# A change to a kernel

A Trainium2 kernel in raw Bass. Each change is traced through the code before it is run; then its result is given, and at the end why.

## The kernel

This version passes the check below. Parts that the changes do not touch are left out, as marked.

~~~python
# ... lines 1 to 6 stand in the diff
BF16 = mybir.dt.bfloat16
ALU = mybir.AluOpType
ACT = mybir.ActivationFunctionType
AX = mybir.AxisListType
B, S, D = 16, 128, 256
TOK = B * S
KT = D // 128
CH = 512
NCH = TOK // CH
BC = CH // S
NH, QLR, KVLR, DR, DN, DV = 32, 192, 64, 64, 128, 128
QR2 = QLR - 128
HG = 4
NG = NH // HG
# ... lines 21 to 24 left out
FF = E * FE + FS
FT = -(-FF // 128)
NR = E + 1
NEG = -1e38
SEG = S + 1
# ... lines 30 to 42 stand in the diff
MW_SLOTS = (6, 7, 8, 10)
WO_SLOTS = (2, 3)
PIECE = 2 * FF // 4
PIECES = ([("d", 0, a, 4, 128) for a in range(0, FT - 1, 4)] + [("d", 0, FT - 1, 1, FF - 128 * (FT - 1))]
          + [("gu", k, a, PIECE, 128) for k in range(KT) for a in range(0, 2 * FF, PIECE)])
EARLY = len([q for q in PIECES if q[0] == "d"])
STAGES = 3
def fw(f):
    return min(128, FF - 128 * f)
class Linked:
    def __init__(self, eng, sem):
        self.eng, self.sem, self.base, self.made = eng, sem, 0, 0
    def start(self, base):
        self.base, self.made = base, 0
    def link(self, result):
        result.then_inc(self.sem, 1)
        self.made += 1
        self.eng.wait_ge(self.sem, self.base + self.made)
def decoder_program(nc, xT_d, ctx_d, td_d, tf_d, qaw_d, qaln_d, kvw_d, kvln_d, head_d, wr_d,
                    wgu_d, wd_d, rope_d, mask_d, ident_d, low_d, sel_d, out_d):
    stack = ExitStack()
    with stack:
        def sem(name):
            return stack.enter_context(nc.semaphore(name))
        def sb(ctx, name, shape, dt=F32):
            return ctx.enter_context(nc.sbuf_tensor(name, shape, dt))
        x = sb(stack, "x", [128, KT, TOK])
# ... lines 70 to 77 left out
        xw = sb(stack, "xw", [128, KT, WT])
        sqw = sb(stack, "sqw", [128, KT, WT])
# ... lines 80 to 85 left out
        qq, e1, e2 = (sb(stack, n, [128, SEGS, S]) for n in ("qq", "e1", "e2"))
# ... lines 87 to 93 left out
        att = ExitStack()
# ... lines 95 to 100 left out
        qn1h = sb(att, "qn1h", [128, TOK], F32R)
        qn1l = sb(att, "qn1l", [128, TOK], F32R)
        qn2 = sb(att, "qn2", [128, TOK], F32R)
        ka = sb(att, "ka", [128, TOK])
        ckv = sb(att, "ckv", [128, B, KVLR + 1])
        raw_m = sb(att, "raw_m", [128, HG, MCOL])
        raw_v = sb(att, "raw_v", [128, HG, VCOL])
        mwh = sb(att, "mwh", [128, HG, 2, 128], F32R)
        mwl = sb(att, "mwl", [128, HG, 2, 128], F32R)
# ... lines 110 to 121 left out
        qaw = sb(att, "qaw", [128, KT, 128 + 2 * QR2])
# ... lines 123 to 133 left out
        ffn = ExitStack()
        wguh = sb(ffn, "wguh", [128, KT, 2 * FF], F32R)
        wgul = sb(ffn, "wgul", [128, KT, 2 * FF], F32R)
        sel = sb(ffn, "sel", [2 * NR, FT * 128], F32R)
# ... lines 138 to 140 left out
        staging = ExitStack()
        selraw = sb(staging, "selraw", [2 * NR, FT * 128])
# ... lines 143 to 147 left out
        wdh = sb(ffn, "wdh", [128, FT, D], F32R)
        wdl = sb(ffn, "wdl", [128, FT, D], F32R)
        stage = sb(ffn, "stage", [128, STAGES, PIECE])
        ffn.close()
        x_in = [sem(f"x_in{t}") for t in range(NCH)]
        ident_in, w_in, const_in, raw_m_in, raw_v_in, v_in, sel_in, out_done = (sem(n) for n in (
            "ident_in", "w_in", "const_in", "raw_m_in", "raw_v_in", "v_in", "sel_in", "out_done"))
        stage_in = [sem(f"stage_in{i}") for i in range(STAGES)]
        const_set = sem("const_set")
        cast_set = sem("cast_set")
        (pmean_done, pxc_done, psq_done, pvar_done, pstat_set, prinv_set, lvar_done, lstat_set, lrinv_set, pr_done, pxn_done, qproj_done, kproj_done,
         qsquares_set, ksquares_set, raw_set, qr_done, qn_set, kr_done, ckn_set, keys_set, ckvT_done, ckv_set) = (
            sem(n) for n in ("pmean_done", "pxc_done", "psq_done", "pvar_done", "pstat_set", "prinv_set",
                             "lvar_done", "lstat_set", "lrinv_set", "pr_done",
                             "pxn_done", "qproj_done", "kproj_done", "qsquares_set", "ksquares_set", "raw_set",
                             "qr_done", "qn_set", "kr_done", "ckn_set", "keys_set", "ckvT_done", "ckv_set"))
        prep_chain = sem("prep_chain")
        mw_done, mwh_set, mwl_set, rot_set, wo_done, woh_set, wol_set = (sem(n) for n in (
            "mw_done", "mwh_set", "mwl_set", "rot_set", "wo_done", "woh_set", "wol_set"))
        qp_done, qs_set, qu_set, qcos_set, q_set = (sem(n) for n in (
            "qp_done", "qs_set", "qu_set", "qcos_set", "q_set"))
        s_done, max_done, p_done, pT_done, pT_set, pv_done, o_done, oT_done, oTh_set, oTl_set = (
            sem(n) for n in ("s_done", "max_done", "p_done", "pT_done", "pT_set", "pv_done",
                             "o_done", "oT_done", "oTh_set", "oTl_set"))
        rsum_set, y_done, y_added = sem("rsum_set"), sem("y_done"), sem("y_added")
        piece_h, sel_set = sem("piece_h"), sem("sel_set")
        piece_l = [sem("piece_l0"), sem("piece_l1")]
        decay_exp, wkv_ready = sem("decay_exp"), sem("wkv_ready")
        mean_done, xc_done, sq_done, var_done, stat_set, rinv_set, r_done, xn_done = (sem(n) for n in (
            "mean_done", "xc_done", "sq_done", "var_done", "stat_set", "rinv_set", "r_done", "xn_done"))
        (kp_set, ww_set, pp_set, qmax_set, d1_set, d2_set, d3_set, d4_set, e1b_set, e2b_set, e1_set, e2_set, g_set, states_set, e2v_set,
         e1a_set, n_set, wkv_done) = (
            sem(n) for n in ("kp_set", "ww_set", "pp_set", "qmax_set", "d1_set", "d2_set", "d3_set", "d4_set", "e1b_set", "e2b_set", "e1_set",
                             "e2_set", "g_set", "states_set", "e2v_set", "e1a_set", "n_set", "wkv_done"))
        hh_set, hl_set, logit_done, lmax_set, lexp_set, cw_set, cT_done, cT_set = (sem(n) for n in (
            "hh_set", "hl_set", "logit_done", "lmax_set", "lexp_set", "cw_set", "cT_done", "cT_set"))
        primed = (gate_done, up_done, share_done, silu_done, mix_done, prod_done, acth_set, actl_set,
# ... lines 185 to 191 stand in the diff
        WO_BANK, MW_BANK = Y_BANK, Y_BANK + 1
        G_BANK, U_BANK, C_BANK, Z_BANK, W_BANK = 0, 2, 4, 5, 7
        def bank(i):
            return ps[:, i, :]
        def toks(t):
            return bass.ds(t * CH, CH)
        def f32(ap):
            return ap.bitcast(F32)
# ... lines 200 to 203 left out
        def wtoks(w):
            return bass.ds(w * WT, WT)
        def held(w):
            return bass.ds((w % (2 * WAVES)) * WT, WT)
        def over_k(ap):
            return ap.unsqueeze(1).to_broadcast([ap.shape[0], KT, ap.shape[-1]])
        def now(eng, s, value):
            if not (isinstance(value, int) and value <= 0):
                eng.wait_ge(s, value)
        def over_groups(eng, body):
            body(0, True, False)
            with eng.Fori(1, NG - 1) as gi:
                body(gi, False, False)
            body(NG - 1, False, True)
        NORM_COLS, LATENT_COLS = slice(0, BC), slice(BC, 3 * BC)
        def wave_part(c, step):
            return WAVES * (c + 1) + step // PARTS, step % PARTS
# ... lines 221 to 224 left out
        def rotated(j):
            return raw_m[:, j, MCOL - 2 * DR:].rearrange("p (a c) -> p a c", a=2)
# ... lines 227 to 238 left out
        def _(sp):
            sp.dma_start(x[:, :, toks(0)], xT_d[:, :, toks(0)]).then_inc(x_in[0], 16)
            sp.dma_start(ident[:, :], ident_d).then_inc(ident_in, 16)
            for dst, src in ((qaw[:, :, :], qaw_d), (kvw[:, :, :], kvw_d), (lnw[:, 0:2], qaln_d),
                             (lnw[0:KVLR, 2:3], kvln_d), (rope[:, :, :], rope_d)):
                sp.dma_start(dst, src).then_inc(w_in, 16)
            for t in range(1, NCH):
                sp.dma_start(x[:, :, toks(t)], xT_d[:, :, toks(t)]).then_inc(x_in[t], 16)
            for dst, src in ((maskf[:, :], mask_d), (td[:, :], td_d),
                             (tf[:, :], tf_d), (wr[:, :, :], wr_d),
                             (low[:, :, :], low_d)):
                sp.dma_start(dst, src).then_inc(const_in, 16)
            def load_m(gi):
                sp.dma_start(raw_m[:, :, :].rearrange("p a b -> p (a b)"),
                             head_d[bass.ds(gi, 1), :, 0:HG * MCOL].rearrange("a p n -> (a p) n")
                             ).then_inc(raw_m_in, 16)
# ... lines 255 to 260 left out
            with sp.Fori(1, NG) as gi:
                sp.wait_ge(mw_done, gi * HG)
# ... lines 263 to 270 left out
            def load_piece(n):
# ... lines 272 to 275 left out
                if kind == "gu":
                    src, dst = wgu_d[128 * k:128 * k + 128, a:a + w], stage[:, n % STAGES, 0:w]
                else:
                    src = wd_d[128 * a:128 * a + rows * w, :].rearrange("(f p) n -> p f n", p=rows)
                    dst = stage[0:rows, n % STAGES, 0:w * D].rearrange("p (f n) -> p f n", n=D)
                sp.dma_start(dst, src).then_inc(stage_in[n % STAGES], 16)
            for n in range(EARLY + STAGES):
                load_piece(n)
            for w in range(1, WAVES):
                sp.wait_ge(wkv_done, w)
                load_v_wave(w)
            sp.wait_ge(y_added, KT * NG * NCH)
# ... lines 288 to 290 left out
            with sp.Fori(0, NCH - 1) as c:
                for i in range(WAVES):
                    w = WAVES * (c + 1) + i
# ... lines 294 to 301 left out
        def _(pool):
# ... lines 303 to 321 left out
            def rot_parts(head, j):
                pool.wait_ge(mwh_set, head + 1)
                pool.tensor_tensor(mwl[:, j, :, KVLR:], rotated(j), f32(mwh[:, j, :, KVLR:]), ALU.subtract
                                   ).then_inc(rot_set, 1)
            def times_sine(job):
                pool.wait_ge(qs_set, job + 1)
                now(pool, q_set, job)
# ... lines 329 to 334 left out
            def inverse_deviation(w, i):
                pool.wait_ge(stat_set, 2 * w + i + 1)
                pool.tensor_tensor(rinv[:, :], stat[:, :], power[:, 0:WB], ALU.pow).then_inc(rinv_set, 1)
            def pool_part(w, part):
                if part in (1, 12):
                    inverse_deviation(w, part // 12)
                elif part == 3:
                    before, after = pp[:, :, 0:S], pp[:, :, 1:]
                    pool.wait_ge(pp_set, w + 1)
                    pool.tensor_tensor(e1b[:, :, 1:], before, after, ALU.subtract).then_inc(d1_set, 1)
                    pool.tensor_tensor(e2b[:, :, 1:], kp[:, :, 1:], after, ALU.subtract).then_inc(d2_set, 1)
                elif part == 6:
# ... lines 347 to 353 stand in the diff
                elif part == 8:
                    pool.wait_ge(e1_set, w + 1)
                    pool.wait_ge(states_set, w + 1)
                    pool.tensor_tensor(g[:, :, 1:], e1[:, :, :], aa[:, :, 0:S], ALU.mult).then_inc(e1a_set, 1)
                elif part == 9:
                    pool.wait_ge(e1a_set, w + 1)
                    pool.tensor_tensor(g[:, :, 1:], g[:, :, 1:], v[:, :, :], ALU.add).then_inc(n_set, 1)
                elif part == 14:
                    pool.wait_ge(hh_set, w + 1)
                    pool.tensor_tensor(hl[:, :, held(w)], xw[:, :, :], f32(hh[:, :, held(w)]), ALU.subtract
                                       ).then_inc(hl_set, 1)
            def low_piece(n):
                raw, hi, lo = piece(n)
                pool.wait_ge(piece_h, n + 1)
                pool.tensor_tensor(lo, raw, f32(hi), ALU.subtract).then_inc(piece_l[0], 1)
            def pool_group(gi, first, last):
                for k in range(QUADS):
# ... lines 371 to 375 left out
                    if last:
                        if k < EARLY:
                            low_piece(k)
                        for part in QUAD_PARTS.get(k, ()):
                            pool_part(0, part)
            over_groups(pool, pool_group)
            for n, (w, part) in enumerate(BETWEEN):
                pool_part(w, part)
                if EARLY + n < len(PIECES) and not by_dve(EARLY + n):
                    low_piece(EARLY + n)
            def pool_chunk(c, waves):
                for f in range(FT):
# ... lines 388 to 403 stand in the diff
                dve.tensor_tensor(xc[:, t % 2, :, :], x[:, :, toks(t)], over_k(bank(NORM_BANK)), ALU.subtract
                                  ).then_inc(pxc_done, 1)
            def query_latent(t):
                dve.wait_ge(raw_set, t + 1)
# ... lines 408 to 413 left out
                dve.tensor_tensor(qn1l[:, toks(t)], pt1[:, :], f32(qn1h[:, toks(t)]), ALU.subtract)
                low_rows = qn2[QR2:, toks(t)]
                link(dve.tensor_tensor(low_rows, pt2[QR2:, :], f32(low_rows), ALU.subtract))
                dve.sem_inc(qn_set, 1)
            def key_latent(t):
                dve.wait_ge(kr_done, t + 1)
                now(dve, ckvT_done, t)
# ... lines 421 to 429 left out
            def statistic(src, cols, ready, done, t):
                dve.wait_ge(ready, t + 1)
                dve.tensor_tensor(pstat[:, cols], src[:, cols], epsr[:, cols], ALU.add).then_inc(done, 1)
# ... lines 433 to 436 left out
                                  ).then_inc(pxn_done, 1)
            center_chunk(0)
            norm_chunk(0)
# ... lines 440 to 445 stand in the diff
                    norm_chunk(u + 1)
                if u:
                    query_latent(u - 1)
# ... lines 449 to 455 left out
            dve.memset(wdec[:, :, 0:1], NEG)
            dve.memset(kp[:, :, 0:1], NEG)
            dve.memset(e1b[:, :, 0:1], 0.0)
# ... lines 459 to 469 stand in the diff
                                  ).then_inc(wol_set, 1)
            def take_query(job, m):
                par = m // HG % 2
                dve.wait_ge(qs_set, job + 1)
                now(dve, s_done, HG * (m // HG) - HG + job - m)
# ... lines 475 to 481 left out
            def negative_max(n, m):
                dve.wait_ge(s_done, n + 1)
                now(dve, p_done, n - 1)
# ... lines 485 to 487 left out
            def normalise(n):
# ... lines 489 to 492 left out
                now(dve, oT_done, n)
# ... lines 494 to 496 left out
            def outputs_low(n, m):
                par, b = m // BC % 2, m % BC
                dve.wait_ge(oTh_set, n + 1)
                dve.tensor_tensor(oTl[:, par, :, b * S:b * S + S],
                                  bank(OT_BANK)[:, 0:NP * S].rearrange("p (a s) -> p a s", a=NP),
                                  f32(oTh[:, par, :, b * S:b * S + S]), ALU.subtract).then_inc(oTl_set, 1)
            def add_outputs(it, c):
                for m in range(KT):
# ... lines 505 to 512 stand in the diff
            negative_max(0, 0)
            wave = Linked(dve, wave_chain)
            def flat(a):
                return a[:, :, :].rearrange("p a b -> p (a b)")
            def ktile(a, k):
                return a[:, WB * k:WB * (k + 1), :]
            def over_e(ap):
                return ap.unsqueeze(2).to_broadcast([128, WB, E])
            def center(w, i):
                now(dve, hl_set, w)
                dve.wait_ge(mean_done, 2 * w + i + 1)
                dve.tensor_tensor(xw[:, :, :], x[:, :, wtoks(w)], over_k(bank(W_BANK)[:, 0:WT]), ALU.subtract
                                  ).then_inc(xc_done, 1)
            def variance(w, i):
                dve.wait_ge(var_done, 2 * w + i + 1)
                dve.tensor_scalar(stat[:, :], bank(W_BANK)[:, 0:WB], LN_EPS, None, ALU.add).then_inc(stat_set, 1)
            def running_maximum(w):
                dve.wait_ge(r_done, 2 * w + 1)
                for k in range(KT):
                    last = dve.tensor_tensor(ktile(kp, k)[:, :, 1:], by_b(xw[:, k, :]), by_b(bank(W_BANK)[:, 0:WT]),
# ... lines 533 to 536 left out
            def output_maximum(w):
                dve.wait_ge(ww_set, w + 1)
                dve.wait_ge(pp_set, w + 1)
                dve.tensor_tensor(qq[:, :, :], e2[:, :, :], pp[:, :, 0:S], ALU.max).then_inc(qmax_set, 1)
                dve.wait_ge(qmax_set, w + 1)
                dve.tensor_tensor(e1[:, :, :], pp[:, :, 0:S], qq[:, :, :], ALU.subtract).then_inc(d3_set, 1)
# ... lines 543 to 549 left out
            def denominator(w):
                dve.wait_ge(e1_set, w + 1)
                dve.wait_ge(e2_set, w + 1)
                wave.link(dve.tensor_tensor(qq[:, :, :], e1[:, :, :], bb[:, :, 0:S], ALU.mult))
                wave.link(dve.tensor_tensor(qq[:, :, :], qq[:, :, :], e2[:, :, :], ALU.add))
            def add_wkv(w):
                dve.wait_ge(n_set, w + 1)
                wave.link(dve.tensor_tensor(e1[:, :, :], g[:, :, 1:], qq[:, :, :], ALU.mult))
                for k in range(KT):
                    xs = by_b(x[:, k, wtoks(w)])
                    last = dve.tensor_tensor(xs, xs, ktile(e1, k), ALU.add)
                last.then_inc(wkv_done, 1)
            def logits(w):
# ... lines 563 to 566 left out
                dve.tensor_tensor(pr[:, :, :], lg[:, :, 0:E], over_e(rt[:, 0, :]), ALU.subtract).then_inc(lmax_set, 1)
            def choose(w):
# ... lines 569 to 584 left out
                dve.tensor_tensor(cwp[:, :, NR:], cw[:, :, :], f32(cwp[:, :, 0:NR]), ALU.subtract).then_inc(cw_set, 1)
            def dve_part(w, part):
                if part == 0:
                    wave.start(LINKS * w)
                if part in (0, 11):
                    center(w, part // 11)
                elif part in (1, 12):
                    variance(w, part // 12)
                elif part == 2:
                    running_maximum(w)
                elif part == 3:
                    output_maximum(w)
                elif part == 4:
                    dve.tensor_tensor(e2[:, :, :], e2[:, :, :], qq[:, :, :], ALU.subtract).then_inc(d4_set, 1)
# ... lines 599 to 608 stand in the diff
                elif part == 13:
                    dve.wait_ge(r_done, 2 * w + 2)
                    dve.tensor_tensor(xw[:, :, :], xw[:, :, :], over_k(bank(W_BANK)[:, 0:WT]), ALU.mult
                                      ).then_inc(xn_done, 1)
                elif part == 14:
                    logits(w)
                elif part == 15:
                    choose(w)
                    assert wave.made == LINKS, wave.made
            def dve_group(gi, first, last):
                for k in range(QUADS):
# ... lines 620 to 636 left out
                    if k in MW_SLOTS and not last:
                        j = MW_SLOTS.index(k)
                        mw_low(HG * gi + HG + j, j)
                    if last:
                        for part in QUAD_PARTS.get(k, ()):
                            dve_part(0, part)
            over_groups(dve, dve_group)
            normalise(NG * QUADS - 1)
            outputs_low(NG * QUADS - 1, QUADS - 1)
            add_outputs(NG * NCH - 1, NCH - 1)
            def low_piece(n):
                raw, hi, lo = piece(n)
                dve.wait_ge(piece_h, n + 1)
                dve.tensor_tensor(lo, raw, f32(hi), ALU.subtract).then_inc(piece_l[1], 1)
            for n, (w, part) in enumerate(BETWEEN):
                dve_part(w, part)
# ... lines 653 to 656 left out
            def dve_chunk(c, waves):
                for f in range(FT):
                    w, n, free = fw(f), FT * c + f + 1, FT * c + max(f - 1, 0) + 1
                    part = act_t[0:w, f % 2, :]
                    if waves:
                        dve_part(*wave_part(c, 2 * f))
                    dve.wait_ge(up_done, n + 1)
                    dve.wait_ge(silu_done, n + 1)
# ... lines 665 to 675 stand in the diff
                                      ).then_inc(z_added, 1)
# ... lines 677 to 682 stand in the diff
                act.activation(sq[:, :, :], xc[:, t % 2, :, :], ACT.Square).then_inc(psq_done, 1)
            square_chunk(0)
# ... lines 685 to 690 stand in the diff
                    now(act, lvar_done, u)
                    act.wait_ge(qproj_done, u + 1)
                    act.activation(sqp[:, 0:2, :], ps[:, P_BANK:P_BANK + 2, :], ACT.Square).then_inc(qsquares_set, 1)
                    act.activation(raw[:, u % 2, 0:2, :], ps[:, P_BANK:P_BANK + 2, :], ACT.Copy)
                if u >= 2:
                    t = u - 2
                    act.wait_ge(ckvT_done, t + 1)
                    act.activation(ckv[:, BC * t:BC * (t + 1), 0:KVLR],
                                   bank(RQ_BANK)[:, 0:BC * KVLR].rearrange("p (b c) -> p b c", c=KVLR), ACT.Copy
                                   ).then_inc(ckv_set, 1)
                if u < NCH:
                    act.wait_ge(kproj_done, u + 1)
                    act.activation(sqp[:, 2, :], bank(P_BANK + 2), ACT.Square).then_inc(ksquares_set, 1)
                    act.activation(raw[:, u % 2, 2:4, :], ps[:, P_BANK + 2:P_BANK + 4, :], ACT.Copy
                                   ).then_inc(raw_set, 1)
            act.wait_ge(ident_in, 16)
            act.wait_ge(const_in, 16 * 5)
# ... lines 708 to 719 stand in the diff
                act.activation(woh[:, j, :], bank(WO_BANK)[:, 0:D], ACT.Copy).then_inc(woh_set, 1)
            def exponentials(n, m):
                act.wait_ge(max_done, n + 1)
                now(act, pT_done, n - 1)
# ... lines 724 to 727 left out
            def probs_out(n):
                act.wait_ge(pT_done, n + 1)
                now(act, pv_done, n)
                act.activation(pT[:, :, :].rearrange("p h q -> p (h q)"), bank(PT_BANK), ACT.Copy
                               ).then_inc(pT_set, 1)
            def outputs_high(n, m, it):
                par, b = m // BC % 2, m % BC
                act.wait_ge(oT_done, n + 1)
                now(act, y_done, KT * (it - 1))
                act.activation(oTh[:, par, :, b * S:b * S + S],
                               bank(OT_BANK)[:, 0:NP * S].rearrange("p (a s) -> p a s", a=NP), ACT.Copy
                               ).then_inc(oTh_set, 1)
            def swap_halves(job):
                half = DR // 2
                act.wait_ge(qp_done, job + 1)
# ... lines 743 to 750 stand in the diff
            def square(w, i):
                act.wait_ge(xc_done, 2 * w + i + 1)
                act.activation(sqw[:, :, :], xw[:, :, :], ACT.Square).then_inc(sq_done, 1)
            def exp_of(a, ready, done, w):
                act.wait_ge(ready, w + 1)
                act.activation(a, a, ACT.Exp).then_inc(done, 1)
            def act_part(w, part):
                if part in (0, 11):
                    square(w, part // 11)
                elif part == 3:
                    act.wait_ge(kp_set, w + 1)
                    for k in range(KT):
                        rows = slice(WB * k, WB * (k + 1))
                        last = act.activation(e2[:, rows, :], kp[:, rows, 1:], ACT.Identity, bias=tf[:, k:k + 1])
                    last.then_inc(ww_set, 1)
                elif part == 5:
                    act.wait_ge(d1_set, w + 1)
                    for k in range(KT):
                        a = e1b[:, WB * k:WB * (k + 1), 1:]
                        last = act.activation(a, a, ACT.Exp, bias=td[:, k:k + 1])
                    last.then_inc(e1b_set, 1)
                    exp_of(e2b[:, :, 1:], d2_set, e2b_set, w)
                    exp_of(e1[:, :, :], d3_set, e1_set, w)
                    exp_of(e2[:, :, :], d4_set, e2_set, w)
                elif part == 13:
                    act.wait_ge(xn_done, w + 1)
                    act.activation(hh[:, :, held(w)], xw[:, :, :], ACT.Copy).then_inc(hh_set, 1)
                elif part == 14:
                    act.wait_ge(lmax_set, w + 1)
                    act.activation(pr[:, :, :], pr[:, :, :], ACT.Exp)
                    act.activation(lg[:, :, E], lg[:, :, E], ACT.Exp, scale=-1.0).then_inc(lexp_set, 1)
                elif part == 16:
                    act.wait_ge(cT_done, w + 1)
                    act.activation(cT[:, held(w)], bank(W_BANK)[0:2 * NR, 0:WT], ACT.Copy).then_inc(cT_set, 1)
            def high_piece(n):
                raw, hi, _ = piece(n)
                act.wait_ge(stage_in[n % STAGES], 16 * (n // STAGES + 1))
                act.activation(hi, raw, ACT.Copy).then_inc(piece_h, 1)
            def act_group(gi, first, last):
                for k in range(QUADS):
# ... lines 791 to 801 left out
                    if k in MW_SLOTS and not last:
                        j = MW_SLOTS.index(k)
                        mw_high(HG * gi + HG + j, j, QUADS * gi + QUADS - HG + j + 1)
                    if last:
                        if k < EARLY:
                            high_piece(k)
                        for part in QUAD_PARTS.get(k, ()):
                            act_part(0, part)
            act.wait_ge(wkv_ready, 1)
            over_groups(act, act_group)
            outputs_high(NG * QUADS - 1, QUADS - 1, NG * NCH - 1)
            for n, (w, part) in enumerate(BETWEEN):
                act_part(w, part)
                if EARLY + n < len(PIECES):
                    if n == 0:
                        act.wait_ge(y_added, KT * NG * NCH)
                    high_piece(EARLY + n)
            def act_chunk(c, waves):
                for f in range(FT):
                    w, n, free = fw(f), FT * c + f + 1, FT * c + max(f - 1, 0) + 1
                    act.wait_ge(gate_done, n + 1)
                    act.wait_ge(mix_done, free)
# ... lines 824 to 834 stand in the diff
            def mm(out, lhsT, rhs, start, stop, **kw):
                return pe.matmul(out, lhsT, rhs, start=start, stop=stop, **kw)
            def mm3(out, wh, wl, rh, rl, start=True, stop=True):
                mm(out, wh, rh, start, False)
                mm(out, wh, rl, False, False)
                return mm(out, wl, rh, False, stop)
            def mean_of(out, src):
# ... lines 842 to 847 stand in the diff
                mean_of(bank(NORM_BANK), lambda k: x[:, k, toks(t)]).then_inc(pmean_done, 1)
            def mean_squares(out, b, parts):
                for i, (src, w) in enumerate(parts):
                    last = mm(out[:, b:b + 1], src[:, b * S:(b + 1) * S], w, i == 0, i == len(parts) - 1)
# ... lines 852 to 857 left out
            def latent_squares(t):
                now(pe, lstat_set, t)
# ... lines 860 to 862 left out
                for b in range(BC):
                    mean_squares(out, b, [(sqp[:, 0, :], meanl_w[:, 0:1]), (sqp[0:QR2, 1, :], meanl_w[0:QR2, 0:1])])
                    last = mean_squares(out[:, BC:], b, [(sqp[0:KVLR, 2, :], meanl_w[0:KVLR, 1:2])])
                last.then_inc(lvar_done, 1)
            def spread_chunk(out, col):
                for b in range(BC):
                    last = mm(out[:, b * S:(b + 1) * S], prinv[:, col + b:col + b + 1].to_broadcast([128, 128]),
                              ident[:, :], True, True)
                return last
            def project(u, weights, i):
                for j in range(2):
                    for k in range(KT):
                        last = mm(bank(P_BANK + i + j), weights[:, k, 128 * j:128 * (j + 1)], xc[:, u % 2, k, :],
# ... lines 876 to 882 left out
            variances_chunk(0)
            pe.wait_ge(ident_in, 16)
            spread_norm(0)
            pe.wait_ge(w_in, 16 * 5)
# ... lines 887 to 892 stand in the diff
                    project(u, qaw, 0).then_inc(qproj_done, 1)
                if u >= 2:
                    t = u - 2
                    pe.wait_ge(ckn_set, t + 1)
# ... lines 897 to 905 left out
                if 0 < u <= NCH:
                    pe.wait_ge(lrinv_set, u)
                    now(pe, ckv_set, u - 1)
                    spread_chunk(bank(RQ_BANK), BC).then_inc(qr_done, 1)
                    now(pe, ckn_set, u - 1)
                    spread_chunk(bank(RK_BANK), 2 * BC).then_inc(kr_done, 1)
                if u + 1 < NCH:
# ... lines 913 to 927 stand in the diff
                now(pe, y_added, KT * projected)
                for a in range(2):
                    last = mm(bank(WO_BANK)[a * KVLR:(a + 1) * KVLR, 0:D], raw_v[:, 2 * j + a, 0:KVLR],
                              raw_v[:, 2 * j + a, KVLR:], True, True)
                last.then_inc(wo_done, 1)
            def queries(job, m, gi):
                c, j = m // HG % NCH, m % HG
                pe.wait_ge(mwl_set, HG * gi + j + 1)
                pe.wait_ge(rot_set, HG * gi + j + 1)
                now(pe, qcos_set, job)
                out = bank(Q_BANK)
                mm3(out, mwh[:, j, 0, :], mwl[:, j, 0, :], qn1h[:, toks(c)], qn1l[:, toks(c)], True, False)
                mm(out, mwh[:, j, 1, :], qn2[:, toks(c)], False, False)
                mm(out, mwl[0:QR2, j, 1, :], qn2[0:QR2, toks(c)], False, True).then_inc(qp_done, 1)
            def scores(n, m, jobs):
                par, b = m // BC % 2, m % BC
                key = bass.ds((m % QUADS) * S, S)
                now(pe, p_done, n - 1)
                pe.wait_ge(q_set, jobs)
                out = bank(S_BANK + m % 2)
                mm(out, identb[:, :], maskb[:, :].unsqueeze(1).to_broadcast([128, HG, S]), True, True)
                for j in range(HG):
                    part = out[:, j * S:(j + 1) * S]
                    last = mm(part, qa[:, par, j, b * S:(b + 1) * S], ka[:, key], False, True,
                              skip_group_check=True)
                last.then_inc(s_done, 1)
            def transpose_probs(n, m):
                pe.wait_ge(p_done, n + 1)
                now(pe, pT_set, n)
# ... lines 957 to 959 left out
            def weigh_values(n, m):
                pe.wait_ge(pT_set, n + 1)
                now(pe, o_done, n)
                for j in range(HG):
                    last = mm(bank(PV_BANK)[:, j * (KVLR + 1):(j + 1) * (KVLR + 1)], pT[:, j, :],
                              ckv[:, m % QUADS, :], True, True)
                last.then_inc(pv_done, 1)
            def transpose_outputs(n):
                pe.wait_ge(o_done, n + 1)
                now(pe, oTl_set, n)
# ... lines 970 to 973 left out
            def project_outputs(it, par, gi, heads, wave_read=None, wave_count=0):
                pe.wait_ge(oTl_set, BC * (it + 1))
                pe.wait_ge(wol_set, NP * (gi + 1))
                pe.wait_ge(mwl_set, heads)
                for m in range(KT):
                    now(pe, y_added, KT * (it - 1) + m + 1)
                    if wave_read is not None and m == W_BANK - Y_BANK:
                        pe.wait_ge(wave_read, wave_count)
                    cols = slice(128 * m, 128 * (m + 1))
                    for a in range(NP):
                        last = mm3(bank(Y_BANK + m), woh[:, a, cols], wol[:, a, cols], oTh[:, par, a, :],
                                   oTl[:, par, a, :], a == 0, a == NP - 1)
                    last.then_inc(y_done, 1)
            pe.wait_ge(ckv_set, NCH)
# ... lines 988 to 995 stand in the diff
            def variances(w, i):
                pe.wait_ge(sq_done, 2 * w + i + 1)
                for b in range(WB):
                    for k in range(KT):
                        last = mm(bank(W_BANK)[:, b:b + 1], sqw[:, k, b * S:(b + 1) * S], mean_w[:, 0:1],
                                  k == 0, k == KT - 1)
                last.then_inc(var_done, 1)
            def spread(w, i):
                pe.wait_ge(rinv_set, 2 * w + i + 1)
                for b in range(WB):
                    last = mm(bank(W_BANK)[:, b * S:(b + 1) * S], rinv[:, b:b + 1].to_broadcast([128, 128]),
                              ident[:, :], True, True)
                last.then_inc(r_done, 1)
            def pe_part(w, part):
                if part in (0, 11):
                    if part == 0:
                        now(pe, cT_set, w)
                        if isinstance(w, int) and w == 0:
                            pe.wait_ge(y_added, KT * (NG - 1) * NCH + KT)
                    else:
                        pe.wait_ge(wkv_done, w + 1)
                    mean_of(bank(W_BANK)[:, 0:WT], lambda k: x[:, k, wtoks(w)]).then_inc(mean_done, 1)
                elif part in (1, 12):
                    variances(w, part // 12)
                elif part in (2, 13):
                    spread(w, part // 13)
                elif part == 14:
                    pe.wait_ge(xn_done, w + 1)
                    for b in range(WB):
                        for k in range(KT):
                            last = mm(bank(W_BANK)[:, b * NR:(b + 1) * NR], xw[:, k, b * S:(b + 1) * S], wr[:, k, :],
                                      k == 0, k == KT - 1)
                    last.then_inc(logit_done, 1)
                elif part == 16:
# ... lines 1030 to 1034 left out
            def pe_group(gi, first, last):
                for k in range(QUADS):
# ... lines 1037 to 1042 left out
                    if k % BC == 1 and (k > 1 or not first):
# ... lines 1044 to 1046 left out
                        project_outputs(it, (k // BC + 1) % 2, gi if k > 1 else gi - 1, HG * (gi + 1) + absorbed, *in_use)
# ... lines 1048 to 1050 left out
                    projected = NCH * gi + (k - 1) // BC
                    if k in WO_SLOTS:
                        j = WO_SLOTS.index(k)
                        absorb_outputs(NP * gi + j, j, gi, projected)
                    if k in MW_SLOTS and not last:
                        j = MW_SLOTS.index(k)
                        absorb_queries(HG * gi + HG + j, j, gi + 1, projected)
                    if last:
                        for part in QUAD_PARTS.get(k, ()):
# ... lines 1060 to 1066 stand in the diff
            for engine in range(2):
                pe.wait_ge(piece_l[engine], lows(len(PIECES), engine))
            pe.wait_ge(piece_h, len(PIECES))
            pe.wait_ge(sel_set, 1)
# ... lines 1071 to 1076 left out
            def share(f, c):
                mm(bank(C_BANK), sel[:, 128 * f:128 * (f + 1)], cT[:, bass.ds((c % 2) * CH, CH)], True, True
                   ).then_inc(share_done, 1)
            def down(n, f, share_free=None):
                w = fw(f)
                pe.wait_ge(actl_set, n + 1)
                for m in range(KT):
                    if m == KT - 1 and share_free is not None:
                        pe.wait_ge(prod_done, share_free)
                    cols = slice(128 * m, 128 * (m + 1))
                    last = mm3(bank(Z_BANK + m), wdh[0:w, f, cols], wdl[0:w, f, cols], acth[0:w, f % 3, :],
                               actl[0:w, f % 3, :], f == 0, f == FT - 1)
                last.then_inc(down_done, 1)
            def banks_free(n, f):
                pe.wait_ge(mix_done, n - f + max(f - 1, 0))
            def pe_chunk(c, waves):
                for f in range(FT):
                    w, n = fw(f), FT * c + f + 1
                    if f == 0:
                        pe.wait_ge(hl_set, WAVES * (c + 1))
                    if f < FT - 1:
# ... lines 1098 to 1101 left out
                    if waves:
                        pe_part(*wave_part(c, 2 * f))
# ... lines 1104 to 1106 left out
                    if f == FT - 2:
                        banks_free(n + 1, f + 1)
                    if f == 2:
                        pe.wait_ge(z_added, KT * c + 1)
                    if f == 0:
                        pe.wait_ge(cT_set, WAVES * (c + 1))
# ... lines 1113 to 1122 stand in the diff
    ang = np.arange(S, dtype=np.float32)[None, :] * inv[:, None]
    cos, sin, one = np.cos(ang), np.sin(ang), np.ones((DR, S), np.float32)
    sc = np.float32(SCALE)
    rope = np.stack([np.concatenate([one, cos, cos]), np.concatenate([one, -sin, sin]),
                     np.concatenate([one, cos * sc, cos * sc]), np.concatenate([one, -sin * sc, sin * sc])], 1)
    expert = np.concatenate([np.repeat(np.arange(E), FE), np.full(FS, E), np.full(FT * 128 - FF, -1)])
# ... lines 1129 to 1134 left out
def kernel(x, ctx_2048, L0_attn_q_a_w, L0_attn_q_a_ln_w, L0_attn_q_b_w, L0_attn_kv_a_w, L0_attn_kv_a_ln_w,
           L0_attn_kv_b_w, L0_attn_o_w, L0_xattn_time_decay, L0_xattn_time_first, L0_ffn_Wr, L0_ffn_Wg,
           L0_ffn_Wu, L0_ffn_Wd, L0_ffn_Sg, L0_ffn_Su, L0_ffn_Sd, L0_ffn_Wsg):
    import concourse.bacc as bacc
    from concourse.bass_utils import run_bass_kernel_spmd
    def feature_major(a):
        return np.asarray(a).reshape(TOK, KT, 128).transpose(2, 1, 0)
# ... lines 1142 to 1147 left out
    qb = qb.reshape(QLR, NH, DN + DR)
    kvb = kvb.reshape(KVLR, NH, DN + DV)
# ... lines 1150 to 1152 left out
    vo = np.concatenate([kvb[:, :, DN:].transpose(2, 1, 0), ow.reshape(NH, DV, D).transpose(1, 0, 2)], 2)
    def by_group(a):
        return a.reshape(128, NG, -1).transpose(1, 0, 2)
# ... lines 1156 to 1158 left out
    given = [
# ... lines 1160 to 1165 left out
        ("head", np.concatenate([by_group(m), by_group(vo)], 2)),
# ... lines 1167 to 1177 left out
    args.append(nc.dram_tensor("out", (128, KT, TOK), F32, kind="ExternalOutput").ap())
# ... lines 1179 to 1181 left out
~~~

## The check

Each version is built for the chip and then run in the instruction-level simulator with its race detector on. The run must end, and the outputs must be finite and agree with the reference within bounds. A version can fail by a data race, a semaphore race, a deadlock, NaN or inf, wrong values, a read of memory that it has not written, or a refusal by the build. The simulator fills memory that was never written with NaN and refuses most reads of bytes that still belong to an earlier tile.

## Change 1, to the kernel above

~~~diff
--- before.py
+++ after.py
@@ -1,6 +1,6 @@
 import concourse.bass as bass
 from concourse import mybir
-from contextlib import ExitStack, contextmanager
+from contextlib import ExitStack
 import numpy as np
 F32 = mybir.dt.float32
 F32R = mybir.dt.float32r
@@ -30,13 +30,12 @@
 LN_EPS, RMS_EPS = 1e-5, 1e-6
 WT = 256
 WB = WT // S
-NW = TOK // WT
 WAVES = CH // WT
 SEGS = KT * WB
 PARTS = 17
-QUAD_PARTS = {6: (0,), 7: (1,), 8: (2,), 9: (3, 4), 10: (5,), 11: (6,), 12: (7,), 13: (8, 9), 14: (10,), 15: (11,)}
-BETWEEN = [(0, part) for part in range(12, PARTS)] + [(w, part) for w in range(1, WAVES) for part in range(PARTS)]
 LINKS = 17
+QUAD_PARTS = {6: (0,), 7: (1,), 8: (2,), 9: (3, 4), 10: (5,), 11: (6,), 12: (7, 8), 13: (9, 10), 14: (11,), 15: (12,)}
+BETWEEN = [(0, part) for part in range(13, PARTS)] + [(w, part) for w in range(1, WAVES) for part in range(PARTS)]
 MCOL = 128 + 2 * QR2 + KVLR + 2 * DR
 VCOL = KVLR + D
 LEAD = 6
@@ -185,7 +184,6 @@
                   down_done, z_added) = [
             sem(n) for n in ("gate_done", "up_done", "share_done", "silu_done", "mix_done",
                              "prod_done", "acth_set", "actl_set", "down_done", "z_added")]
-        primed_set = sem("primed_set")
         wave_chain = sem("wave_chain")
         NORM_BANK, LSTAT_BANK, RK_BANK, RQ_BANK, P_BANK = 0, 1, 2, 3, 4
         S_BANK, PT_BANK, PV_BANK, OT_BANK, Q_BANK, Y_BANK = 0, 2, 3, 4, 5, 6
@@ -347,7 +345,6 @@
                     pool.wait_ge(v_in, 16 * (w + 1))
                     pool.wait_ge(e2b_set, w + 1)
                     pool.tensor_tensor(g[:, :, 1:], e2b[:, :, 1:], v[:, :, :], ALU.mult).then_inc(g_set, 1)
-                elif part == 7:
                     pool.wait_ge(e2_set, w + 1)
                     pool.wait_ge(g_set, w + 1)
                     pool.tensor_tensor(v[:, :, :], e2[:, :, :], v[:, :, :], ALU.mult).then_inc(e2v_set, 1)
@@ -388,16 +385,21 @@
                     w, n = fw(f), FT * c + f + 1
                     if waves:
                         pool_part(*wave_part(c, 2 * f))
+                    if waves:
+                        pool_part(*wave_part(c, 2 * f + 1))
                     pool.wait_ge(acth_set, n + 1)
                     pool.tensor_tensor(actl[0:w, f % 3, :], act_t[0:w, f % 2, :], f32(acth[0:w, f % 3, :]),
                                        ALU.subtract).then_inc(actl_set, 1)
-                    if waves:
-                        pool_part(*wave_part(c, 2 * f + 1))
             over_chunks(pool, pool_chunk)
         @block.vector
         def _(dve):
             linked = Linked(dve, prep_chain)
             link = linked.link
+            def mw_low(head, j, src=bank(MW_BANK)):
+                dve.wait_ge(mwh_set, head + 1)
+                dve.tensor_tensor(mwl[:, j, :, 0:KVLR],
+                                  src[:, 0:2 * KVLR].rearrange("p (a c) -> p a c", a=2),
+                                  f32(mwh[:, j, :, 0:KVLR]), ALU.subtract).then_inc(mwl_set, 1)
             def center_chunk(t):
                 dve.wait_ge(pmean_done, t + 1)
                 now(dve, kproj_done, t - 1)
@@ -440,6 +442,10 @@
             for u in range(NCH + 1):
                 if u:
                     statistic(bank(LSTAT_BANK), LATENT_COLS, lvar_done, lstat_set, u - 1)
+                if u == NCH:
+                    for j in range(HG):
+                        mw_low(j, j, bank(P_BANK + j))
+                if u:
                     dve.wait_ge(w_in, 16 * 5)
                 if u + 1 < NCH:
                     center_chunk(u + 1)
@@ -459,11 +465,6 @@
             dve.memset(e2b[:, :, 0:1], 0.0)
             link(dve.memset(g[:, :, 0:1], 0.0))
             dve.sem_inc(wkv_ready, 1)
-            def mw_low(head, j):
-                dve.wait_ge(mwh_set, head + 1)
-                dve.tensor_tensor(mwl[:, j, :, 0:KVLR],
-                                  bank(MW_BANK)[:, 0:2 * KVLR].rearrange("p (a c) -> p a c", a=2),
-                                  f32(mwh[:, j, :, 0:KVLR]), ALU.subtract).then_inc(mwl_set, 1)
             def wo_low(pair, j):
                 dve.wait_ge(woh_set, pair + 1)
                 dve.tensor_tensor(wol[:, j, :], bank(WO_BANK)[:, 0:D], f32(woh[:, j, :]), ALU.subtract
@@ -505,8 +506,6 @@
                     dve.wait_ge(y_done, KT * it + m + 1)
                     dve.tensor_tensor(x[:, m, toks(c)], x[:, m, toks(c)], bank(Y_BANK + m), ALU.add
                                       ).then_inc(y_added, 1)
-            for j in range(HG):
-                mw_low(j, j)
             for job in range(LEAD - 1):
                 take_query(job, job)
                 add_sine(job, job)
@@ -599,10 +598,10 @@
                 elif part == 6:
                     denominator_state(w)
                     denominator(w)
-                elif part == 7:
+                elif part == 8:
                     numerator_state(w)
-                elif part in (8, 9):
-                    half = ktile(qq, part - 8)
+                elif part in (7, 9):
+                    half = ktile(qq, part // 9)
                     wave.link(dve.reciprocal(half, half))
                 elif part == 10:
                     add_wkv(w)
@@ -665,11 +664,11 @@
                     dve.wait_ge(actl_set, free)
                     dve.tensor_tensor(part, act_s[0:w, f % 2, :], bank(U_BANK + f % 2)[0:w, :], ALU.mult
                                       ).then_inc(mix_done, 1)
+                    if waves:
+                        dve_part(*wave_part(c, 2 * f + 1))
                     dve.wait_ge(share_done, n + 1)
                     dve.wait_ge(mix_done, n + 1)
                     dve.tensor_tensor(part, part, bank(C_BANK)[0:w, :], ALU.mult).then_inc(prod_done, 1)
-                    if waves:
-                        dve_part(*wave_part(c, 2 * f + 1))
                 dve.wait_ge(down_done, FT * (c + 1) + 1)
                 for m in range(KT):
                     dve.tensor_tensor(x[:, m, toks(c)], x[:, m, toks(c)], bank(Z_BANK + m), ALU.add
@@ -677,6 +676,12 @@
             over_chunks(dve, dve_chunk)
         @block.scalar
         def _(act):
+            def mw_high(head, j, freed, src=bank(MW_BANK)):
+                act.wait_ge(mw_done, head + 1)
+                now(act, qp_done, freed)
+                act.activation(mwh[:, j, :, 0:KVLR],
+                               src[:, 0:2 * KVLR].rearrange("p (a c) -> p a c", a=2), ACT.Copy)
+                act.activation(mwh[:, j, :, KVLR:], rotated(j), ACT.Copy).then_inc(mwh_set, 1)
             def square_chunk(t):
                 act.wait_ge(pxc_done, t + 1)
                 now(act, pvar_done, t)
@@ -685,6 +690,9 @@
             for u in range(NCH + 2):
                 if u + 1 < NCH:
                     square_chunk(u + 1)
+                if u == NCH:
+                    for j in range(HG):
+                        mw_high(j, j, 0, bank(P_BANK + j))
                 if u < NCH:
                     now(act, keys_set, u - 1)
                     now(act, qn_set, u - 1)
@@ -708,12 +716,6 @@
             act.activation(maskb[:, :], maskf[:, :], ACT.Copy)
             act.activation(identb[:, :], ident[:, :], ACT.Copy).then_inc(cast_set, 1)
             act.activation(td[:, :], td[:, :], ACT.Exp).then_inc(decay_exp, 1)
-            def mw_high(head, j, freed):
-                act.wait_ge(mw_done, head + 1)
-                now(act, qp_done, freed)
-                act.activation(mwh[:, j, :, 0:KVLR],
-                               bank(MW_BANK)[:, 0:2 * KVLR].rearrange("p (a c) -> p a c", a=2), ACT.Copy)
-                act.activation(mwh[:, j, :, KVLR:], rotated(j), ACT.Copy).then_inc(mwh_set, 1)
             def wo_high(pair, j, freed):
                 act.wait_ge(wo_done, pair + 1)
                 now(act, y_done, freed)
@@ -743,8 +745,6 @@
                 now(act, qu_set, job)
                 act.activation(qs[KVLR:KVLR + half, :], bank(Q_BANK)[KVLR + half:, :], ACT.Copy)
                 act.activation(qs[KVLR + half:, :], bank(Q_BANK)[KVLR:KVLR + half, :], ACT.Copy).then_inc(qs_set, 1)
-            for j in range(HG):
-                mw_high(j, j, 0)
             for job in range(LEAD):
                 swap_halves(job)
             exponentials(0, 0)
@@ -824,11 +824,11 @@
                     act.activation(act_s[0:w, f % 2, :], bank(G_BANK + f % 2)[0:w, :], ACT.Silu).then_inc(silu_done, 1)
                     if waves:
                         act_part(*wave_part(c, 2 * f))
+                    if waves:
+                        act_part(*wave_part(c, 2 * f + 1))
                     act.wait_ge(down_done, FT * c + max(f - 2, 0) + 1)
                     act.wait_ge(prod_done, n + 1)
                     act.activation(acth[0:w, f % 3, :], act_t[0:w, f % 2, :], ACT.Copy).then_inc(acth_set, 1)
-                    if waves:
-                        act_part(*wave_part(c, 2 * f + 1))
             over_chunks(act, act_chunk)
         @block.tensor
         def _(pe):
@@ -842,6 +842,16 @@
                 for k in range(KT):
                     last = mm(out, mean_w[:, :], src(k), k == 0, k == KT - 1)
                 return last
+            def absorb_queries(head, j, gi, projected, out=bank(MW_BANK)):
+                pe.wait_ge(raw_m_in, 16 * (gi + 1))
+                if not isinstance(gi, int) or gi > 0:
+                    pe.wait_ge(mwl_set, head)
+                now(pe, y_added, KT * projected)
+                keys = raw_m[:, j, 128 + 2 * QR2:128 + 2 * QR2 + KVLR]
+                for a in range(2):
+                    last = mm(out[:, a * KVLR:(a + 1) * KVLR],
+                              raw_m[:, j, 128 * a:128 * (a + 1)], keys, True, True)
+                last.then_inc(mw_done, 1)
             def means(t):
                 pe.wait_ge(x_in[t], 16)
                 now(pe, pxn_done, t)
@@ -887,6 +897,10 @@
             for u in range(NCH + 2):
                 if u + 1 < NCH:
                     means(u + 1)
+                if u == NCH:
+                    pe.wait_ge(raw_set, NCH)
+                    for j in range(HG):
+                        absorb_queries(j, j, 0, 0, bank(P_BANK + j))
                 if u < NCH:
                     pe.wait_ge(pxn_done, u + 1)
                     now(pe, raw_set, u)
@@ -913,15 +927,6 @@
                     spread_norm(u + 1)
                 if u < NCH:
                     latent_squares(u)
-            def absorb_queries(head, j, gi, projected):
-                pe.wait_ge(raw_m_in, 16 * (gi + 1))
-                now(pe, mwl_set, head)
-                now(pe, y_added, KT * projected)
-                keys = raw_m[:, j, 128 + 2 * QR2:128 + 2 * QR2 + KVLR]
-                for a in range(2):
-                    last = mm(bank(MW_BANK)[:, a * KVLR:(a + 1) * KVLR],
-                              raw_m[:, j, 128 * a:128 * (a + 1)], keys, True, True)
-                last.then_inc(mw_done, 1)
             def absorb_outputs(pair, j, gi, projected):
                 pe.wait_ge(raw_v_in, 16 * (gi + 1))
                 now(pe, wol_set, pair)
@@ -988,8 +993,7 @@
             pe.wait_ge(keys_set, NCH)
             pe.wait_ge(raw_set, NCH)
             pe.wait_ge(cast_set, 1)
-            for j in range(HG):
-                absorb_queries(j, j, 0, 0)
+            pe.wait_ge(mwl_set, HG)
             for job in range(LEAD):
                 queries(job, job, 0)
             scores(0, 0, HG)
@@ -1060,7 +1064,7 @@
                             pe_part(0, part)
             over_groups(pe, pe_group)
             transpose_outputs(NG * QUADS - 1)
-            project_outputs(NG * NCH - 1, (NCH - 1) % 2, NG - 1, NH, xc_done, 2)
+            project_outputs(NG * NCH - 1, (NCH - 1) % 2, NG - 1, NH, stat_set, 2)
             pe.wait_ge(y_added, KT * NG * NCH)
             for w, part in BETWEEN:
                 pe_part(w, part)
@@ -1113,10 +1117,11 @@
                     if f >= 2:
                         down(n - 2, f - 2, n)
                     share(f, c)
+                    if f == FT - 1:
+                        down(n - 1, f - 1)
                     if waves:
                         pe_part(*wave_part(c, 2 * f + 1))
-                for f in (FT - 2, FT - 1):
-                    down(FT * c + f + 1, f)
+                down(FT * (c + 1), FT - 1)
             over_chunks(pe, pe_chunk)
 def _tables():
     inv = (1.0 / np.float32(10000.0) ** (np.arange(0, DR, 2, dtype=np.float32) / np.float32(DR))).astype(np.float32)
~~~

### Trace

1. The hunks, in order.
- Imports, `NW`: `contextmanager` and `NW` go. `QUAD_PARTS` moves parts 8, 10, 11, 12 one place earlier; `BETWEEN` starts at part 13.
- `primed_set` goes.
- Pool: part 7 joins part 6 (`g`, `v`, `e2v_set`); `pool_chunk` runs both wave parts before `actl`.
- DVE: `mw_low` moves up with a `src`, runs at `u == NCH` on banks 4..7; parts 7, 8, 9 reordered; `dve_part(2f+1)` now precedes the `prod_done` write.
- ACT: `mw_high` likewise; both wave parts precede `acth`.
- PE: `absorb_queries` likewise on banks 4..7; `mwl_set` wait before the queries; final projection waits `stat_set` 2, not `xc_done` 2; `down(FT-2)` moves before the last wave part.

2. Removed names: no printed line uses `NW`, `primed_set` or `contextmanager`. Unprinted lines cannot be read, but no diff line alters a use.

3. Early absorb, banks. `P_BANK + j` is 4, 5, 6, 7. Could ACT still read projections there? The last readers are the `sqp` squares and `raw` copies of u = 3, the final one adding `raw_set`. PE does `pe.wait_ge(raw_set, NCH)`, value 4, and ScalarE is strict FIFO, so the four copies are behind that count. No printed DVE or Pool prep line uses these banks.

4. Early absorb, data. PE waits `raw_m_in` 16; ACT waits `mw_done` j+1, so `rotated(j)` is landed too; DVE waits `mwh_set` j+1. `freed` is 0, so `now` emits nothing. The skipped `mwl_set` wait matters only for a shared bank, and the four heads have one bank each. In group 0 the call passes `gi + 1` = 1, so the wait on `mwl_set` 4+j is issued; register values also issue it. `mwh`, `mwl` and `raw_m` are allocated ahead of `qaw`, and no printed line overlays them during preparation.

5. Reuse of 4..7 afterwards: queries write bank 5, outputs bank 4, Y and MW banks 6 and 7. The added `pe.wait_ge(mwl_set, HG)` orders all four DVE reads ahead, and each follows its ACT read through `mwh_set`.

6. Does the early block deadlock? PE at u=4 needs ACT's u=3 `raw_set`, which needs `keys_set` and `qn_set` 2, `lvar_done` 3, `ckvT_done` 2 and `kproj_done` 4, all from PE u ≤ 3. ACT at u=4 needs only PE's absorbs. DVE first issues `statistic(3)`, fed by `latent_squares(3)`, then `mw_low`. PE's next wait, `ckn_set` 3, belongs to latent t=2, a chunk whose statistics are finished at u=3. The chain runs forward.

7. Part 6 on Pool: `g = e2b*v`, then waits `e2_set` and `g_set` w+1, then rewrites `v`. `e2_set` comes from ACT part 5, fed by DVE part 4 and Pool part 3, all earlier. The read of `v` finishes through `g_set` before the write.

8. DVE order: part 7 gives `part // 9` = 0, part 9 gives 1; part 8 is the numerator. Both reciprocals follow the linked denominator and precede `add_wkv`. Pool part 8 waits `states_set` from DVE part 8, which can use Pool part 6. The number of links per wave is unchanged, so 17 still holds.

9. Last group, bank 7. The projections fall at k = 1, 5, 9, 13. Part 11 is now at k=14: `mean_of(bank(W_BANK)...)`, one quad after k=13's projection into bank 7, with only `pe.wait_ge(wkv_done, w + 1)` ahead. Is that projection already added? `wkv_done` comes from DVE part 10, now at k=13 and at the end of `dve_group`'s iteration. If `add_outputs` for that projection stands in the same iteration before the parts, its bank read precedes `wkv_done` on a strict FIFO queue. Were it at k=14, PE could overwrite an unread sum. The deciding DVE lines are left out; no printed line shows a violation. This remains the open risk.

10. Part 12 at k=15: PE waits `sq_done` 2 and writes variances into bank 7; DVE reads them and adds `stat_set` 2. The mean was consumed before, as `sq_done` 2 follows `xc_done` 2. The closing `project_outputs(..., stat_set, 2)` therefore waits for the last wave reader. DVE does part 12 before its closing `normalise`, so PE is not stuck.

11. Part 13 now comes at n=0 of `BETWEEN`, so ACT writes `hh` before its own `y_added` wait. Could that hit attention storage still in use? ACT waits `xn_done`, from DVE after `r_done`, and PE issues that spread after `pe.wait_ge(y_added, KT * NG * NCH)`. The chain supplies the same order. Eight pieces remain after EARLY = 5; 21 entries suffice.

12. FFN loop. There are 34 wave steps and FT = 17. At f, DVE needs PE part 2f+1 before `prod`; PE reaches it after `share(f)` and `down(f-2)`, which need only `prod` of f-1 and `actl` of f-2. ACT's part 2f+1 needs DVE's same part, no longer behind `prod(f)`; Silu precedes both. Pool's parts need earlier or equal parts. First trip: f=0 runs parts 0 and 1; PE part 1 waits ACT's square of part 0, issued before `acth`. Middle: f=8 runs wave 0 part 16 and wave 1 part 0, both fed in order.

13. Last trip f=16: `down(n-1, 15)` waits `actl_set` for f=15, which Pool issues after part 31; that part needs `hh_set` of step 30. PE part 33 then needs `cw_set` of step 32. After the loop `down(FT*(c+1), 16)` has the same n. Accumulation stays 14, 15, 16 with the stop last, and `down_done` counts are unchanged.

14. Weighing: the riskiest new access visible in full is the absorb into banks 4..7, closed by `raw_set` NCH before and `mwl_set` HG after. The part 11 mean at k=14 depends on the unprinted place of `add_outputs`; if that were late, a race on bank 7 would come first. Nothing printed fails, so a pass is forecast.

Verdict before the run: it passes the check (chance of passing: 75 in 100).

### Result

The version passed the check.

## Why change 1 passed

A near version deadlocked:

~~~text
DeadlockException: Deadlock detected!
simulate(): machine quiescent with 42 timeline(s) still parked — deadlock:
  core 0 I-1952: parked on SemWait { wait: SyncWait { sync_type: semaphore, id: 181, ant_name: Some("ww_set"), wait_mode: sem_ge_reg, wait_value: None, wait_reg: Some("DVE_tmp_1941") }, receive_overhead_ns: 11 }
  core 0 I-3538: parked on SemWait { wait: SyncWait { sync_type: semaphore, id: 211, ant_name: Some("prod_done"), wait_mode: sem_ge_reg, wait_value: None, wait_reg: Some("Activation_tmp_3531") }, receive_overhead_ns: 8 }
[cut]
~~~

From that version to this one:

~~~diff
--- before.py
+++ after.py
@@ -386,9 +386,9 @@
                     if waves:
                         pool_part(*wave_part(c, 2 * f))
+                    if waves:
+                        pool_part(*wave_part(c, 2 * f + 1))
                     pool.wait_ge(acth_set, n + 1)
                     pool.tensor_tensor(actl[0:w, f % 3, :], act_t[0:w, f % 2, :], f32(acth[0:w, f % 3, :]),
                                        ALU.subtract).then_inc(actl_set, 1)
-                    if waves:
-                        pool_part(*wave_part(c, 2 * f + 1))
             over_chunks(pool, pool_chunk)
         @block.vector
@@ -825,9 +825,9 @@
                     if waves:
                         act_part(*wave_part(c, 2 * f))
+                    if waves:
+                        act_part(*wave_part(c, 2 * f + 1))
                     act.wait_ge(down_done, FT * c + max(f - 2, 0) + 1)
                     act.wait_ge(prod_done, n + 1)
                     act.activation(acth[0:w, f % 3, :], act_t[0:w, f % 2, :], ACT.Copy).then_inc(acth_set, 1)
-                    if waves:
-                        act_part(*wave_part(c, 2 * f + 1))
             over_chunks(act, act_chunk)
         @block.tensor
~~~

The new risk is in the FFN loop. DVE now runs `dve_part(*wave_part(c, 2 * f + 1))` before the multiply that adds `prod_done`. At f = 1 this is wave step 3, part 3, where `output_maximum` does `dve.wait_ge(ww_set, w + 1)`. Only ACT's part 3 adds `ww_set`, so ACT must reach that part without the `prod_done` of the same f.

In this version it does: ACT's call for step 2f + 1 stands above `act.wait_ge(prod_done, n + 1)`. Part 3 on ACT needs `kp_set`, which the earlier `running_maximum` likely supplies; its closing lines are left out. DVE then gets `ww_set`, finishes part 3 and issues the product.

In the near version the ACT call stood after `acth`. ACT waited for `prod_done` at f = 1, while DVE waited for `ww_set` ahead of that product. The message shows both halves: a wait on `ww_set` with a DVE register and one on `prod_done` with an `Activation` register. The other 40 parked timelines are cut, and f = 1 is likely rather than printed.

The Trainium skill ("PSUM — Partial Sum Buffer") states that the ScalarE and VectorE queues are strict FIFO, so these two waits formed a cycle. The early absorb stays ordered by `raw_set` at NCH and `mwl_set` at HG.

On a chip. No chip run of this version is shown, and a pass in the simulator leaves that open.

The trace in hindsight. The forecast was right. Step 12 decided it by tracing the loop without a cycle, but between ACT and DVE it named only "ACT's part 2f+1 needs DVE's same part". That holds for part 11 (`xc_done`); the deadly edge is the reverse one at part 3, DVE waiting on ACT's `ww_set`, which it never named.

Step 6 is false in "all from PE u ≤ 3": `qn_set` is added by `dve.sem_inc(qn_set, 1)`; the values 2, 2, 3, 2 and 4 recount correctly. Its "ACT at u=4 needs only PE's absorbs" holds for the early block alone: later in the same iteration ACT also waits for `ckvT_done` 3.

Step 9 rested on left-out `dve_group` lines; the pass settles its bank 7 doubt for the simulator only. Step 12's FT = 17 is inferred, since FE and FS are not printed, and step 13's `cw_set` wait lies in left-out lines.

To carry over. When one engine's work part is moved ahead of a semaphore increment, list what that part waits for and check that the producing engine issues it before its own wait on that increment, in both directions between the engines.
